# A change to a kernel

A Trainium2 kernel in raw Bass. Each change is traced through the code before it is run; then its result is given, and at the end why.

## The inputs

The reference program's inputs, by name, type and shape:

~~~text
L0_attn_emb: float32 [4, 1024, 128]
L0_attn_Wa_w: float32 [8, 128, 128]
L0_attn_Wa_b: float32 [8, 128]
L0_attn_Wb_w: float32 [8, 128, 128]
L0_attn_Wb_b: float32 [8, 128]
L0_attn_C_w: float32 [8, 128, 128]
L0_attn_C_b: float32 [8, 128]
L0_attn_D_w: float32 [128, 128]
L0_attn_D_b: float32 [128]
L0_attn_Wout_w: float32 [128, 128]
L0_attn_Wout_b: float32 [128]
L0_attn_hn_g: float32 [8, 128]
L0_attn_hn_b: float32 [8, 128]
L0_attn_head_w: float32 [8]
L0_attn_ffn1_w: float32 [512, 128]
L0_attn_ffn1_b: float32 [512]
L0_attn_ffn2_w: float32 [128, 512]
L0_attn_ffn2_b: float32 [128]
L0_attn_proj_w: float32 [128, 128]
L0_attn_proj_b: float32 [128]
L0_attn_norm_g: float32 [128]
L0_attn_norm_b: float32 [128]
L0_ffn_Wfc_s: float32 [128, 512]
L0_ffn_bfc_s: float32 [512]
L0_ffn_Wproj_s: float32 [512, 128]
L0_ffn_bproj_s: float32 [128]
L0_ffn_Wr: float32 [128, 8]
L0_ffn_Wfc: float32 [8, 128, 512]
L0_ffn_bfc: float32 [8, 512]
L0_ffn_Wproj: float32 [8, 512, 128]
L0_ffn_bproj: float32 [8, 128]
L1_attn_Wq: float32 [128, 128]
L1_attn_bq: float32 [128]
L1_attn_Wk: float32 [128, 128]
L1_attn_bk: float32 [128]
L1_attn_Wv: float32 [128, 128]
L1_attn_bv: float32 [128]
L1_attn_Wo: float32 [128, 128]
L1_attn_bo: float32 [128]
L1_ffn_W1: float32 [512, 128]
L1_ffn_b1: float32 [512]
L1_ffn_W2: float32 [128, 512]
L1_ffn_b2: float32 [128]
~~~

## The kernel

This version passes the check below. Parts that the changes do not touch are left out, as marked.

~~~python
from contextlib import ExitStack
import concourse.bass as bass
from concourse import mybir
F32 = mybir.dt.float32
F32R = mybir.dt.float32r
F16 = mybir.dt.float16
U32 = mybir.dt.uint32
I32 = mybir.dt.int32
ACT = mybir.ActivationFunctionType
ALU = mybir.AluOpType
AX_X = mybir.AxisListType.X
P = 128
EPS = 1e-5
class Steps:
    def __init__(self, eng, sem, apart):
        self.apart = apart
        self.eng, self.sem, self.total, self.turn, self.n = eng, sem, 0, 0, 0
    def done(self, ins):
        ins.then_inc(self.sem, 1)
        self.n += 1
    def wait(self):
        self.eng.wait_ge(self.sem, self.total + self.turn + self.n)
    def link(self, ins):
        self.done(ins)
        self.wait()
    def link_apart(self, ins):
        self.link(ins)
        self.eng.sem_inc(self.apart, 1)
# ... lines 29 to 38 left out
    def at(self, name, n, m=None):
        if m is None:
            return self.sems[name], self.run * self.totals[name] + n
        return self.sems[name][m], self.run * self.totals[name][m] + n
def macaron_kernel(nc, t):
    E = P
    TOKENS, _ = t["x"].shape
    BATCHES = 4
    TB = 4
    TW = TB * P
    TILES = TOKENS // TW
    BLOCKS = TOKENS // P
    MLPS = t["w_mlp"].shape[0]
    EXPERTS = MLPS - 1
# ... lines 53 to 57 left out
    TOP = 2
    assert TW * TILES == TOKENS and SEQ == 2 * TW
    ROWS = TOKENS
    LISTED = TOP * TOKENS // TW + EXPERTS - 1
    with ExitStack() as ctx:
        def sb(name, shape, dt=F32):
            return ctx.enter_context(nc.sbuf_tensor(name, shape, dt))
        def sem(name):
            return ctx.enter_context(nc.semaphore(name))
        bank = [ctx.enter_context(nc.psum_tensor(f"bank{n}", [P, TW], F32)) for n in range(8)]
        xs = nc.dram_tensor("xs", [TOKENS, E], F32, kind="Internal").ap()
        ys = nc.dram_tensor("ys", [LISTED * TW, E], F32, kind="Internal").ap()
        wq = nc.dram_tensor("wq", [EXPERTS, 2, P, 2 * HC * P], F32, kind="Internal").ap()
        X = sb("X", [P, BLOCKS, E])
# ... lines 72 to 74 left out
        got = sb("got", [P, 2, TOP, TB, E])
        stage = got[:].rearrange("p a k b e -> p a (k b e)")
        spare_all = sb("spare_all", [P, 8, TW])
# ... lines 78 to 88 left out
        at = [0]
# ... lines 90 to 95 left out
        rows = sb("rows_sb", [P, t["rows"].shape[0]])
        woutb_row, projb_row, ng_row, nb_row = (rows[:, P * n:P * n + P] for n in range(4))
        head_w = rows[:, 8 * P:8 * P + NH]
        ident = sb("ident", [P, P])
# ... lines 100 to 105 left out
        block_no = sb("block_no", [P, LISTED, EXPERTS])
# ... lines 107 to 111 left out
        before = sb("before", [P, P])
# ... lines 113 to 120 left out
        xT_all = sb("xT", [P, TILES, TW])
        xT = xT_all[:, 0]
        hid = sb("hid", [P, HC, TW])
        hid_hi = sb("hid_hi", [P, 2 * HC, TW], F32R)
        hid_lo = sb("hid_lo", [P, 2 * HC, TW], F32R)
        xh = sb("xh", [P, 2, TW], F32R)
        xl = sb("xl", [P, 2, TW], F32R)
        x_hi, x_lo = xh[:, 0], xl[:, 0]
        acc = sb("acc", [P, TW])
        part = sb("part", [P, TW])
        gate_b = sb("gate_b", [P, 2, TW])
        c_dma = sem("weights_loaded")
        x_dma = [sem(f"x_loaded_{n}") for n in range(3)]
        const_ready = sem("const_ready")
        phase_done = sem("phase_done")
        stored = sem("stored")
        dve_steps_sem, pool_steps_sem, act_steps_sem = sem("dve_step"), sem("pool_step"), sem("act_step")
# ... lines 138 to 143 stand in the diff
        def turn(pe, out, src):
            for b in range(TB):
                ins = nc.tensor.transpose(out[:, b * P:(b + 1) * P], src(b), ident[:])
# ... lines 147 to 150 left out
        XIN, YOUT = 4, 4
        xin = spare_all[:, 0:XIN].rearrange("p a (b e) -> p a b e", b=TB)
        y_out = spare_all[:, XIN:XIN + YOUT]
# ... lines 154 to 157 left out
        top, top_at = (sb(k, [P, TOP, BLOCKS]) for k in ("top", "top_at"))
# ... lines 159 to 161 left out
        at_place = gate_b[:, 1].rearrange("p (k n e) -> p k n e", k=TOP, e=EXPERTS)
        lead = sb("lead", [P, BLOCKS])
        half_tanh = sb("half_tanh", [P, BLOCKS])
        gain_of = sb("gain_of", [P, TOP, BLOCKS])
        pick = sb("pick", [P, TOP, BLOCKS, EXPERTS])
        picks_r = sb("picks_r", [P, BLOCKS * EXPERTS], F32R)
        newly, upto, base = (a.rearrange("p n e -> p (n e)").rearrange("p (e n) -> p e n", e=EXPERTS) for a in for_while[5:])
        place = sb("place", [P, BLOCKS, EXPERTS])
        spot_f, spot_n, spot_hi, spot_lo = (sb(k, [P, TOP * BLOCKS]) for k in ("spot_f", "spot_n", "spot_hi", "spot_lo"))
        COLUMNS = LISTED * TB
        UNITS = TOP * TILES
# ... lines 173 to 175 left out
        row_f, row_over, row_free = (sb(k, [P, COLUMNS]) for k in ("row_f", "row_over", "row_free"))
        list_row = sb("list_row", [P, COLUMNS], U32)
        y_slots = sb("y_slots", [P, TOP, BLOCKS], U32)
# ... lines 179 to 184 stand in the diff
        is_of = sb("is_of", [P, LISTED, EXPERTS])
        tab_f = sb("tab_f", [P, LISTED])
        tab = sb("tab", [P, LISTED], I32)
        wide = sb("wide", [P, LISTED, HC, EXPERTS])
        b_up_of = sb("b_up_of", [P, LISTED, HC])
        b_dn_of = sb("b_dn_of", [P, LISTED])
        shared_in = sem("shared_in")
        raw_in = [sem(f"raw_in_{n}") for n in range(2)]
        wq_stored = [sem(f"wq_stored_{n}") for n in range(WRING)]
        w_hi_ready, w_lo_ready = sem("w_hi_ready"), sem("w_lo_ready")
        NBLK = TILES + LISTED
        STEPS = NBLK * HC
        SHARED = TILES * HC
        LAG, SHARED_LAG = HC, HC - 1
        RING = 2 * HC
        TAIL = 2 * HC
        assert HC == 4
        moe_totals = dict(
# ... lines 203 to 213 stand in the diff
        FIRST_MARKS = 2 * HC
        ROWS_AT = FIRST_MARKS + 2 * (UNITS - 1) // 3 + 2
        def units_at(n):
# ... lines 217 to 229 left out
        def down_at(n):
            m = n - SHARED_LAG
            return m if 0 <= m < SHARED else n - LAG if SHARED + LAG <= n < STEPS + LAG else None
        def hi_by_dve(n):
            return n >= SHARED and n % HC == 1
        def moe_pe(pe, s, first):
# ... lines 236 to 251 left out
            def add_marks(u):
                pe.wait_ge(*s.at("marked", u + 1))
                for m in range(TB):
                    ins = nc.tensor.matmul(bank[6][:, TW - COLUMNS:], marks_lo[:, u % 2, m], marks_hi[:, u % 2, m],
                                           start=(u == 0 and m == 0), stop=(u == UNITS - 1 and m == TB - 1), skip_group_check=True)
                ins.then_inc(s["marks_in"], 1)
            def take(j):
                pe.wait_ge(*s.at("xin_in", 16 * TB * (j // XIN + 1), j % XIN))
                if j > 0:
                    pe.wait_ge(*s.at("x_lo_ready", j))
                turn(pe, bank[7], lambda b: xin[:, j % XIN, b]).then_inc(s["taken"], 1)
            def up(n):
# ... lines 264 to 267 left out
                if j >= 0 and c == 0:
                    pe.wait_ge(*s.at("x_lo_ready", j + 1))
                    pe.wait_ge(*s.at("up_in", 16 * (j // WRING + 1), j % WRING))
                if ups_before(n) > 0:
                    pe.wait_ge(*s.at("gelu_done", ups_before(n)))
                if j < 0:
                    nc.tensor.matmul(out[:], w_shared[:, 0, c * P:(c + 1) * P], xT_all[:, k], start=True, stop=True).then_inc(s["up_done"], 1)
# ... lines 275 to 277 left out
                nc.tensor.matmul(out[:], w_up(j, 0, c), xl[:, j % 2], start=False, stop=True).then_inc(s["up_done"], 1)
            def down(n):
# ... lines 280 to 283 left out
                if j < 0:
                    pe.wait_ge(*s.at("gelu_done", n + 1))
# ... lines 286 to 290 left out
                pe.wait_ge(*s.at("lo_done", n - SHARED + 1))
# ... lines 292 to 322 left out
            for n in range(HC, STEPS + TAIL):
# ... lines 324 to 326 left out
        def moe_act(act, s, first):
# ... lines 328 to 340 left out
            def take(j):
                act.wait_ge(*s.at("taken", j + 1))
                if j >= 2:
                    act.wait_ge(*s.at("up_done", (TILES + j - 1) * HC))
                nc.scalar.copy(xh[:, j % 2], bank[7][:]).then_inc(s["x_hi_ready"], 1)
            def gelu(n):
                k, c = n // HC, n % HC
                if k == TILES and c == 0:
                    act.wait_ge(*s.at("table_ready", 2))
                act.wait_ge(*s.at("up_done", n + 1))
                if HC <= n < SHARED + HC:
                    act.wait_ge(*s.at("down_done", n - HC + 1))
                if n >= SHARED + HC:
                    act.wait_ge(*s.at("lo_done", n - SHARED - HC + 1))
                if n >= SHARED + RING:
                    act.wait_ge(*s.at("down_done", n - RING + 1))
                bias = b_up[:, c:c + 1] if k < TILES else b_up_of[:, k - TILES, c:c + 1]
                if n >= SHARED and not hi_by_dve(n):
                    nc.scalar.activation(hid_hi[:, n % RING], bank[up_bank(n)][:], ACT.Gelu_apprx_tanh, bias=bias)
                nc.scalar.activation(hid[:, n % HC], bank[up_bank(n)][:], ACT.Gelu_apprx_tanh, bias=bias).then_inc(s["gelu_done"], 1)
            def step(n):
# ... lines 362 to 364 left out
                if n < STEPS:
# ... lines 366 to 375 left out
            for n in range(STEPS + TAIL):
                step(n)
                if first and weights_at(n) is not None:
                    split_weights(weights_at(n))
# ... lines 380 to 385 stand in the diff
                   allow_small_or_imprecise_dtypes=True).then_inc(const_ready, 1)
            g.iota(free_row[:], [[0, 1]], base=-TOKENS // 2, channel_multiplier=TOKENS // P,
                   allow_small_or_imprecise_dtypes=True).then_inc(const_ready, 1)
            steps.link(g.memset(not_first[:], 1.0))
            g.memset(not_first[:, :, 0:1], 0.0).then_inc(const_ready, 1)
        def moe_pool(pool, steps, s, first):
# ... lines 392 to 397 left out
            def fetch_rows(j):
                if j == 0:
                    pool.wait_ge(*s.at("rows_ready", 1))
                    pool.wait_ge(*s.at("xn_stored", 16 * TILES))
                if j >= XIN:
                    pool.wait_ge(*s.at("taken", j - XIN + 1))
                pool.wait_ge(*s.at("up_done", HC * (TILES + j - 3) + 2))
# ... lines 405 to 410 left out
                find_rstd(i)
            if first:
                late_consts(g, steps)
# ... lines 414 to 430 stand in the diff
            nc.gpsimd.indirect_dma_start(out=rows_of(i, ring)[:, k, b], out_offset=None, in_=ys,
                                         in_offset=bass.IndirectOffsetOnAxis(ap=y_slots[:, k, n:n + 1], axis=0))\
                .then_inc(s["fetched"][i % ring], 16)
        def moe_combine(dve, steps, s, i, ring):
            v = nc.vector
            dve.wait_ge(*s.at("fetched", 16 * TOP * TB * (i // ring + 1), i % ring))
            for k in range(TOP):
                for b in range(TB):
                    n = i * TB + b
                    ins = v.scalar_tensor_tensor(X[:, n], rows_of(i, ring)[:, k, b], gain_of[:, k, n:n + 1], X[:, n], ALU.mult, ALU.add)
                steps.link(ins)
            dve.sem_inc(s["combined"], 1)
        def moe_dve(dve, steps, s, first):
# ... lines 444 to 453 left out
            def normalize(i):
                dve.wait_ge(*s.at("rstd_ready", i + 1))
                for n in range(i * TB, (i + 1) * TB):
                    ins = v.tensor_scalar(xn_all[:, n], X[:, n], mv_all[:, n, 0:1], rstd_all[:, n:n + 1], ALU.subtract, ALU.mult)
                ins.then_inc(s["xn_ready"], 1)
            def route():
                by_token = bank[2][:, 0:BLOCKS * EXPERTS].rearrange("p (n e) -> p n e", e=EXPERTS)
                of_rank = lambda a: a.unsqueeze(2).broadcast_to([P, BLOCKS, EXPERTS])
                fall = falling[:].unsqueeze(1).broadcast_to([P, BLOCKS, EXPERTS])
                dve.wait_ge(*s.at("logits_in", TILES))
                for k in range(TOP):
                    of = by_token if k == 0 else rest
                    steps.link(v.tensor_reduce(top[:, k], of, AX_X, ALU.max))
                    steps.link(v.tensor_tensor(equal, of, of_rank(top[:, k]), ALU.is_equal))
                    steps.link(v.tensor_tensor(ranked, equal, fall, ALU.mult))
                    steps.link(v.tensor_reduce(top_at[:, k], ranked, AX_X, ALU.max))
# ... lines 470 to 474 left out
                v.tensor_tensor(lead[:], top[:, 0], top[:, 1], ALU.subtract).then_inc(s["lead_ready"], 1)
            def find_spots():
                W = BLOCKS * EXPERTS
                flat = lambda a: a.rearrange("p e n -> p (e n)")
                along = lambda a: a.unsqueeze(2).broadcast_to([P, EXPERTS, BLOCKS])
# ... lines 480 to 482 left out
                steps.done(v.tensor_tensor(base, upto, newly, ALU.subtract))
                steps.link(v.tensor_tensor(over[:], upto[:, :, BLOCKS - 1:BLOCKS].broadcast_to([P, EXPERTS, TILES]), block_starts[:], ALU.is_gt))
                steps.link(v.tensor_reduce(blocks_of[:], over[:], AX_X, ALU.add))
                steps.link(v.tensor_tensor_scan(ends[:], every[:, 0:EXPERTS], blocks_of[:], 0.0, ALU.mult, ALU.add))
                steps.link(v.tensor_tensor(begins[:], ends[:], blocks_of[:], ALU.subtract))
                steps.link(v.scalar_tensor_tensor(upto, along(begins[:]), float(TW), base, ALU.mult, ALU.add))
                steps.link(v.tensor_tensor(place[:], bank[6][:, W:].rearrange("p (n e) -> p n e", e=EXPERTS),
                                           upto.rearrange("p e n -> p n e"), ALU.add))
                steps.link(v.tensor_tensor(at_place, pick[:], place[:].unsqueeze(1).broadcast_to([P, TOP, BLOCKS, EXPERTS]), ALU.mult))
                steps.link(v.tensor_reduce(spot_f[:].rearrange("p (k n) -> p k n", k=TOP), at_place, AX_X, ALU.add))
# ... lines 493 to 495 left out
                steps.link(v.scalar_tensor_tensor(spot_lo[:], spot_hi[:], -float(P), spot_f[:], ALU.mult, ALU.add))
                v.tensor_copy(y_slots[:].rearrange("p k n -> p (k n)"), spot_f[:]).then_inc(s["spots_ready"], 1)
# ... lines 498 to 506 left out
            def keep_rows():
                dve.wait_ge(*s.at("marks_in", UNITS))
                marks = bank[6][:, TW - COLUMNS:]
                steps.done(v.tensor_scalar(row_over[:], marks, 0.0, None, ALU.is_gt))
                steps.link(v.tensor_scalar(row_free[:], marks, 0.0, free_row[:, 0:1], ALU.is_equal, ALU.mult))
                steps.link(v.scalar_tensor_tensor(row_f[:], marks, float(TOKENS // 2), row_over[:], ALU.add, ALU.subtract))
                steps.link(v.tensor_tensor(row_f[:], row_f[:], row_free[:], ALU.add))
                v.tensor_copy(list_row[:], row_f[:]).then_inc(s["rows_ready"], 1)
            def find_experts():
                by_block = [P, LISTED, EXPERTS]
                steps.link(v.tensor_tensor(past[:], block_no[:], ends[:].unsqueeze(1).broadcast_to(by_block), ALU.is_ge))
                steps.link(v.tensor_reduce(expert_of[:], past[:], AX_X, ALU.add))
                steps.done(v.tensor_tensor(is_of[:], expert_no[:].unsqueeze(1).broadcast_to(by_block),
# ... lines 520 to 525 stand in the diff
                for c in range(HC):
                    ins = v.tensor_tensor(wide[:, :, c], is_of[:], up_of[:, c].unsqueeze(1).broadcast_to(by_block), ALU.mult)
                steps.link(ins)
                steps.link(v.tensor_reduce(b_up_of[:], wide[:], AX_X, ALU.add))
                steps.link(v.tensor_tensor(past[:], is_of[:], b_dn[:, 1:].unsqueeze(1).broadcast_to(by_block), ALU.mult))
                v.tensor_reduce(b_dn_of[:], past[:], AX_X, ALU.add).then_inc(s["table_ready"], 1)
# ... lines 532 to 535 left out
            def split_weights(m):
                dve.wait_ge(w_hi_ready, m + 1)
                dst = wr[:, m % WRING]
                v.tensor_tensor(dst[:, :, 1], halves(stage[:, m % 2]), dst[:, :, 0].bitcast(F32), ALU.subtract).then_inc(w_lo_ready, 1)
            def rest_of_x(j):
                dve.wait_ge(*s.at("x_hi_ready", j + 1))
                if j >= 2:
                    dve.wait_ge(*s.at("up_done", (TILES + j - 1) * HC))
                v.tensor_tensor(xl[:, j % 2], bank[7][:], xh[:, j % 2].bitcast(F32), ALU.subtract).then_inc(s["x_lo_ready"], 1)
            def split_hidden(n):
                dve.wait_ge(*s.at("gelu_done", n + 1))
# ... lines 547 to 549 left out
                v.tensor_tensor(hid_lo[:, q], hid[:, n % HC], hid_hi[:, q].bitcast(F32), ALU.subtract).then_inc(s["lo_done"], 1)
            def evict(k):
# ... lines 552 to 554 left out
                if k == TILES:
                    dve.wait_ge(*s.at("table_ready", 2))
                v.tensor_scalar(y_f[k % 2], bank[3 + k % 2][:], b_dn_of[:, k - TILES:k - TILES + 1], None, ALU.add)\
                    .then_inc(s["evicted"], 1)
            def finish(k):
# ... lines 560 to 563 left out
                else:
                    j = k - TILES
                    if j >= YOUT:
                        dve.wait_ge(*s.at("y_stored", 16 * (j // YOUT), j % YOUT))
                    v.tensor_copy(y_out[:, j % YOUT], bank[5][:]).then_inc(s["finished"], 1)
            def step(n):
# ... lines 570 to 574 left out
                if SHARED <= n < STEPS:
# ... lines 576 to 601 left out
            if first:
                dve.wait_ge(const_ready, CONSTS)
            find_spots()
            for n in range(HC, STEPS + TAIL):
# ... lines 606 to 609 left out
                    split_weights(weights_at(n))
                for u in units_at(n):
                    mark(u)
                if n == ROWS_AT - 3:
# ... lines 614 to 619 stand in the diff
            sp.wait_ge(*s.at("xn_ready", i + 1))
            sp.dma_start(xs[i * TW:(i + 1) * TW].rearrange("(b p) e -> p b e", p=P), xn_all[:, i * TB:(i + 1) * TB])\
                .then_inc(s["xn_stored"], 16)
        def moe_sp(sp, s, first):
            if not first:
                for i in range(TILES):
                    store_xn(sp, s, i)
            sp.wait_ge(*s.at("table_ready", 1))
            if first:
                for m in range(WRING):
                    sp.wait_ge(wq_stored[m], 32 * len(range(m, EXPERTS, WRING)))
            def load_up(j):
                if j >= WRING:
                    sp.wait_ge(*s.at("up_done", (TILES + j - WRING + 1) * HC))
                e = sp.value_load(tab[0:1, j:j + 1], min_val=0, max_val=EXPERTS - 1)
                sp.dma_start(wr[:, j % WRING, 0].rearrange("p l n -> p (l n)").bitcast(F32),
                             wq[bass.ds(e, 1), 0].rearrange("a p n -> p (a n)")).then_inc(s["up_in"][j % WRING], 16)
            def load_dn(j):
                if j >= WRING:
                    sp.wait_ge(*s.at("down_done", (TILES + j - WRING + 1) * HC))
                e = sp.value_load(tab[0:1, j:j + 1], min_val=0, max_val=EXPERTS - 1)
                sp.dma_start(wr[:, j % WRING, 1].rearrange("p l n -> p (l n)").bitcast(F32),
                             wq[bass.ds(e, 1), 1].rearrange("a p n -> p (a n)")).then_inc(s["dn_in"][j % WRING], 16)
            def store_y(j):
                sp.wait_ge(*s.at("finished", TILES + j + 1))
                sp.dma_start(ys[j * TW:(j + 1) * TW].rearrange("(b p) e -> p b e", p=P),
                             y_out[:, j % YOUT].rearrange("p (b e) -> p b e", b=TB)).then_inc(s["y_stored"][j % YOUT], 16)
# ... lines 647 to 649 left out
            for j in range(LISTED + 3):
                if j + 2 < LISTED:
                    load_up(j + 2)
                if 2 <= j + 1 < LISTED:
# ... lines 654 to 663 left out
        def setup_pe_at(pe, piece):
            if piece == 1:
                pe.wait_ge(setup_dve, 1)
                nc.tensor.matmul(bank[6][:, 0:P], head_bias[:].broadcast_to([P, P]), wout, start=True, stop=True).then_inc(setup_pe, 1)
# ... lines 668 to 676 left out
        def setup_dve_at(dve, steps, piece):
# ... lines 678 to 693 left out
            if piece in (2, 3):
# ... lines 695 to 697 left out
                v.tensor_tensor(half, half, bank[6][:], ALU.subtract).then_inc(setup_dve, 1)
            if piece == 4:
# ... lines 700 to 705 left out
                v.tensor_reduce(mags2[:, 1:2], scratch, AX_X, ALU.add).then_inc(setup_dve, 1)
# ... lines 707 to 745 left out
        def mix_sems():
            return {k: sem(f"mix_{k}") for k in (
# ... lines 748 to 759 left out
        def mix_pe(pe, s):
# ... lines 761 to 779 left out
            def project_head(q):
                i, h = divmod(q, NH)
                if h == 0:
                    pe.wait_ge(s["x_lo_ready"], i + 1)
# ... lines 784 to 798 left out
            def dx_of(i):
                pe.wait_ge(s["x_lo_ready"], i + 1)
# ... lines 801 to 805 left out
            def base(i):
# ... lines 807 to 817 left out
            def up(i, n):
                pe.wait_ge(s["uT_ready"], i + 1)
                for c in (2 * n, 2 * n + 1):
                    if c == 0 and i + 2 < TILES:
                        pe.wait_ge(s["x_lo_ready"], i + 3)
# ... lines 823 to 841 left out
            pe.wait_ge(s["rows_ready"], 1)
# ... lines 843 to 869 left out
        def mix_act(act, s):
# ... lines 871 to 904 left out
            def keep_x(i):
                act.wait_ge(s["xn_turned"], i + 1)
                nc.scalar.copy(xh[:, i % 2], bank[7][:]).then_inc(s["x_hi_ready"], 1)
# ... lines 908 to 954 left out
        def mix_pool(pool, steps, s, moe):
# ... lines 956 to 979 left out
            def add_head(q):
# ... lines 981 to 983 left out
                if q > 0:
                    pool.wait_ge(s["added"], q)
                pool.wait_ge(s["share_ready"], q + 1)
# ... lines 987 to 993 stand in the diff
                tile, before_it, two_before = mix_tiles(n)
                if 0 <= n - 3 < HEADS:
                    add_head(n - 3)
# ... lines 997 to 1002 left out
                for m in ((2 * n, 2 * n + 1) if n < FETCH_LEAD else (n + FETCH_LEAD,)):
                    if m < (TILES - 2) * TOP * TB:
                        moe_fetch(pool, moe, 2 + m // (TOP * TB), m % (TOP * TB), FETCHED)
        def mix_dve(dve, steps, s, moe):
            v = nc.vector
            def combine(i, k):
                if k == 0:
                    dve.wait_ge(*moe.at("fetched", 16 * TOP * TB * (i // FETCHED + 1), i % FETCHED))
                for b in range(TB):
                    n = i * TB + b
                    ins = v.scalar_tensor_tensor(X[:, n], rows_of(i, FETCHED)[:, k, b], gain_of[:, k, n:n + 1], X[:, n],
                                                 ALU.mult, ALU.add)
                steps.link(ins)
                if k == TOP - 1:
                    dve.sem_inc(moe["combined"], 1)
            def x_stats(i):
                for b in range(TB):
                    ins = v.bn_stats(stats[:, b], X[:, i * TB + b])
                if i > 0:
                    dve.wait_ge(s["rstd_ready"], i)
                steps.link(ins)
                for b in range(TB):
                    ins = v.bn_aggr(mv[:, b], stats[:, b])
                ins.then_inc(s["stats_ready"], 1)
            def rest_of_x(i):
                dve.wait_ge(s["x_hi_ready"], i + 1)
                v.tensor_tensor(xl[:, i % 2], bank[7][:], xh[:, i % 2].bitcast(F32), ALU.subtract).then_inc(s["x_lo_ready"], 1)
# ... lines 1030 to 1048 left out
            def carry_head(q):
                i, h = divmod(q, NH)
                if i % 2 == 0:
                    dve.wait_ge(s["hs_ready"], q + 1)
                    steps.done(v.tensor_copy(carry[:, h:h + 1], hs[:, q % 2, TW - 1:TW]))
# ... lines 1054 to 1075 left out
            def u_of(i):
                dve.wait_ge(s["un_ready"], i + 1)
                steps.link(v.tensor_tensor(u[:], u[:], ng_row.unsqueeze(1).broadcast_to([P, TB, P]), ALU.mult))
                v.tensor_tensor(u[:], u[:], z[i % 2], ALU.add).then_inc(s["u_ready"], 1)
            def add_to_x(i):
# ... lines 1081 to 1086 stand in the diff
            for k in range(2):
                ins = v.tensor_copy(mix_hi[:, k], rows_at[k])
            steps.link(ins)
            for k in range(2):
                ins = v.scalar_tensor_tensor(mix_rows[:, k].rearrange("r (b e) -> r b e", e=P),
                                             rows_at[k].unsqueeze(1).broadcast_to([2, TB, P]), ident[0:2, 1:2],
                                             mix_hi[:, k].bitcast(F32).unsqueeze(1).broadcast_to([2, TB, P]), ALU.mult, ALU.subtract)
            ins.then_inc(s["rows_ready"], 1)
# ... lines 1095 to 1103 stand in the diff
                tile, before_it, two_before = mix_tiles(n)
                add_at = 1 if n < NH else 0
                if phase in (add_at, add_at + 1) and n // NH + 1 < TILES:
                    combine(tile + 1, phase - add_at)
                if phase == H_AT and two_before is not None:
# ... lines 1109 to 1120 left out
                if phase == add_at + 1 and n // NH + 1 < TILES:
                    x_stats(tile + 1)
# ... lines 1123 to 1127 left out
            dve.sem_inc(phase_done, 1)
# ... lines 1129 to 1131 left out
        assert HALF == TW and TB == 4
        ADD_ROWS, STATS_1, TURN_1, UP_1, DOWN_1, BACK_1, TURN_LA, VK, QS, CHUNK_0 = range(10)
        KEEP_Y, OUT, NORM_3, TURN_3, UP_3, DOWN_3, BACK_3 = range(CHUNK_0 + TB, CHUNK_0 + TB + 7)
        BEATS = TB * (TILES - 1) + BACK_3 + 1
        def tile_at(beat, lag):
            i, rest = divmod(beat - lag, TB)
            return i if rest == 0 and 0 <= i < TILES else None
        def chunk_at(beat):
            g = beat - CHUNK_0
# ... lines 1141 to 1149 left out
        bias_rows = hid_hi[0:2, 0:4]
        bias_hi = hid_hi[0:2, 4]
        bias_sign = hid_hi[0:2, 5, 0:P]
# ... lines 1153 to 1158 left out
        ff_yT = [got[:, 0, 0].rearrange("p b e -> p (b e)"), None, got[:, 0, 1].rearrange("p b e -> p (b e)")]
# ... lines 1160 to 1162 left out
        def l1_sems():
            ln = ("stats_ready", "rstd_ready", "xn_ready", "xn_turned")
            ff = ("x_hi", "x_lo", "up_in", "up_out", "down_in", "down_out", "back_in", "tile_done")
            s = {k: [sem(f"l1_{k}_{n}") for n in range(3)] for k in ln}
            s |= {k: [sem(f"l1_{k}_0"), None, sem(f"l1_{k}_2")] for k in ff}
            return s | {k: sem(f"la_{k}") for k in (
# ... lines 1169 to 1173 left out
        def l1_pe(pe, s):
# ... lines 1175 to 1198 left out
            def ff_down(i, n):
                out = bank[ff_down_bank[n]]
                if n == 0:
                    pe.wait_ge(s["up_out"][0], i * HC + 3)
                    for c in range(HC):
                        pe.wait_ge(s["lo_done"], i * HC + c + 1)
# ... lines 1205 to 1219 left out
            def by_token(out, w, row, src):
                nc.tensor.matmul(out[:], bias_sign, bias_rows[:, row], start=True, stop=False, skip_group_check=True)
# ... lines 1222 to 1250 left out
            def turn_y(g):
# ... lines 1252 to 1259 left out
                nc.tensor.matmul(blk(bank[3], b), y_tok[:, b], ident[:], start=(n == 0), stop=True,
                                 skip_group_check=True).then_inc(s["y_in"], 1)
            def out(i):
                pe.wait_ge(s["yT_out"], i + 1)
# ... lines 1264 to 1272 stand in the diff
                if g is not None:
                    sums(g)
                if here(OUT) is not None:
# ... lines 1276 to 1298 left out
                    ff_turn(here(TURN_1), 0)
                if here(TURN_LA) is not None:
                    take(here(TURN_LA), 1, bank[4])
                if here(VK) is not None:
                    project(here(VK), V)
                    project(here(VK), K)
        def l1_act(act, s):
            def normalize(i, n):
                act.wait_ge(s["rstd_ready"][n], i + 1)
                if i > 0:
                    act.wait_ge(s["xn_turned"][n], i)
                for b in range(TB):
                    ins = nc.scalar.activation(ln_xn[n][:, b], X[:, i * TB + b], ACT.Identity, bias=ln_shift[n][:, b:b + 1],
# ... lines 1312 to 1345 left out
            for beat in range(BEATS):
                here = lambda lag: tile_at(beat, lag)
# ... lines 1348 to 1366 left out
                if here(DOWN_1) is not None:
                    keep_down(here(DOWN_1), 0)
                if here(TURN_1) is not None:
                    keep_x(here(TURN_1), 0)
                if here(TURN_LA) is not None:
                    keep_x(here(TURN_LA), 1)
                if here(VK) is not None:
                    keep_projection(here(VK), V)
                    keep_projection(here(VK), K)
        def l1_pool(pool, steps, s, moe):
            g = nc.gpsimd
            def consts():
                g.memset(tri, 1.0)
                steps.link(g.memset(same_head, 1.0))
                g.affine_select(tri, tri, [[1, P]], ALU.is_ge, 0.0, base=0, channel_multiplier=-1).then_inc(s["consts"], 1)
                sh = same_head.rearrange("n (h d) -> n h d", d=HD)
                steps.link(g.affine_select(sh, sh, [[-HD, LH], [0, HD]], ALU.is_ge, 0.0, base=0, channel_multiplier=1))
                g.affine_select(sh, sh, [[HD, LH], [0, HD]], ALU.is_ge, 0.0, base=HD - 1, channel_multiplier=-1).then_inc(s["consts"], 1)
# ... lines 1385 to 1392 left out
            def products(c):
# ... lines 1394 to 1396 left out
                for h in range(2):
# ... lines 1398 to 1401 left out
                    v_of = la_tok[i % 2][V][:, b, heads].rearrange("t (h p) -> t h p", p=HD).unsqueeze(3).broadcast_to(by_head)
                    k_of = la_tok[i % 2][K][:, b, heads].rearrange("t (h n) -> t h n", n=HD).unsqueeze(2).broadcast_to(by_head)
                    g.tensor_tensor(kv[c % 2][:, h].rearrange("t (h p n) -> t h p n", p=HD, n=HD), v_of, k_of, ALU.mult)\
                        .then_inc(s["kv_ready"], 1)
# ... lines 1406 to 1411 stand in the diff
                    products(chunk_at(beat + 1))
                ahead, part_no = divmod(2 * beat + TOP * TB // 2, TOP * TB)
                if beat > STATS_1 and ahead + 1 < TILES:
                    for n in (part_no, part_no + 1):
                        moe_fetch(pool, moe, ahead + 1, n, FETCHED_WIDE)
                if here(BACK_1) is not None:
                    root(here(BACK_1), 1)
                if here(STATS_1) is not None:
                    root(here(STATS_1), 0)
# ... lines 1421 to 1427 stand in the diff
            def find_stats(i, n):
                if i > 0:
                    dve.wait_ge(s["rstd_ready"][n], i)
# ... lines 1431 to 1436 left out
            def rest_of_hidden(i):
                for c in range(HC):
                    dve.wait_ge(s["up_out"][0], i * HC + c + 1)
                    v.tensor_tensor(hid_parts[1][:, c], ff_hid[0][c], hid_parts[0][:, c].bitcast(F32), ALU.subtract)\
                        .then_inc(s["lo_done"], 1)
            def rest_of_x(i, n):
                dve.wait_ge(s["x_hi"][n], i + 1)
                v.tensor_tensor(ff_lo[n], bank[ff_turn_bank[n]][:], ff_hi[n].bitcast(F32), ALU.subtract).then_inc(s["x_lo"][n], 1)
# ... lines 1445 to 1449 left out
            def read_out(g):
# ... lines 1451 to 1457 left out
                for h in range(2):
                    heads = slice(h * HALF // HD, (h + 1) * HALF // HD)
                    q_of = la_tok[i % 2][Q][:, b, heads].rearrange("t (h n) -> t h n", n=HD).unsqueeze(2).broadcast_to(by_head)
# ... lines 1461 to 1465 left out
                v.tensor_reduce(y_tok[:, b].rearrange("t (h f) -> t h f", h=2), qz[:].rearrange("t h (f n) -> t h f n", n=HD),
                                AX_X, ALU.add).then_inc(s["y_ready"], 1)
# ... lines 1468 to 1472 left out
                v.tensor_tensor(state[:, n % 2], bank[2][:, 0:P], same_head, ALU.mult).then_inc(s["s_out"], 1)
            def add_tile(i):
                dve.wait_ge(s["o_in"], i + 1)
# ... lines 1476 to 1494 stand in the diff
                if here(BACK_1) is not None:
                    ff_add(here(BACK_1), 0)
# ... lines 1497 to 1502 stand in the diff
                if here(TURN_1) is not None:
                    rest_of_x(here(TURN_1), 0)
                if here(BACK_3) is not None:
# ... lines 1506 to 1510 left out
                if here(ADD_ROWS) is not None:
                    moe_combine(dve, steps, moe, here(ADD_ROWS), FETCHED_WIDE)
        def l1_sp(sp, s):
            x_out = t["out"].rearrange("(n p) d -> p n d", p=P)
            for i in range(TILES):
                sp.wait_ge(s["tile_done"][2], i + 1)
                sp.dma_start(x_out[:, i * TB:(i + 1) * TB], X[:, i * TB:(i + 1) * TB]).then_inc(stored, 16)
            sp.wait_ge(stored, 16 * TILES)
        moe_s = [Signals(moe_sems, moe_totals, run) for run in range(2)]
# ... lines 1520 to 1526 stand in the diff
            def load_raw(e):
                if e >= 2:
                    sp.wait_ge(w_lo_ready, e - 1)
                sp.dma_start(stage[:, e % 2], t["w_mlp"][e + 1]).then_inc(raw_in[e % 2], 16)
            def store_parts(e):
                sp.wait_ge(w_lo_ready, e + 1)
                for h in range(2):
                    sp.dma_start(wq[e, h], wr[:, e % WRING, h].rearrange("p l n -> p (l n)").bitcast(F32))\
                        .then_inc(wq_stored[e % WRING], 16)
            sp.dma_start(X[:, 0:TB], x_in[:, 0:TB]).then_inc(x_dma[0], 16)
            sp.dma_start(cols[:], t["cols"]).then_inc(cols_dma, 16)
            sp.dma_start(X[:, TB:4 * TB], x_in[:, TB:4 * TB]).then_inc(x_dma[1], 16)
            sp.dma_start(X[:, 4 * TB:BLOCKS], x_in[:, 4 * TB:]).then_inc(x_dma[2], 16)
            sp.dma_start(w_shared[:].rearrange("p h n -> p (h n)"), t["w_mlp"][0]).then_inc(shared_in, 16)
            load_raw(0)
            load_raw(1)
            sp.dma_start(rows[:], t["rows"].partition_broadcast(P)).then_inc(early_dma, 16)
            for dst, name in early_loads:
                sp.dma_start(dst[:], t[name]).then_inc(early_dma, 16)
            for i in range(TILES):
                store_xn(sp, moe_s[0], i)
            for e in range(2, EXPERTS):
                load_raw(e)
                store_parts(e - 2)
            store_parts(EXPERTS - 2)
# ... lines 1552 to 1557 stand in the diff
            l1_sp(sp, l1_s)
        @block.gpsimd
        def _(pool):
            steps = Steps(pool, pool_steps_sem, waits_apart)
            g = nc.gpsimd
            g.memset(neg_half[:], -0.5).then_inc(const_ready, 1)
            steps.link(g.memset(ident[:], 0.0))
            g.affine_select(ident[:], ident[:], [[-1, P]], ALU.not_equal, 1.0, base=0, channel_multiplier=1).then_inc(const_ready, 1)
            g.iota(falling[:], [[-1, EXPERTS]], base=EXPERTS, channel_multiplier=0,
                   allow_small_or_imprecise_dtypes=True).then_inc(const_ready, 1)
            g.iota(expert_no[:], [[1, EXPERTS]], base=0, channel_multiplier=0,
                   allow_small_or_imprecise_dtypes=True).then_inc(const_ready, 1)
            g.iota(column_no[:], [[1, P]], base=0, channel_multiplier=0,
                   allow_small_or_imprecise_dtypes=True).then_inc(const_ready, 1)
            g.iota(token_no[:, 0:BLOCKS // 2], [[P, BLOCKS // 2]], base=-TOKENS // 2, channel_multiplier=1,
                   allow_small_or_imprecise_dtypes=True).then_inc(const_ready, 1)
            g.memset(ones[:], 1.0 / P).then_inc(const_ready, 1)
            g.memset(every[:], 1.0).then_inc(const_ready, 1)
# ... lines 1576 to 1586 stand in the diff
            pe.wait_ge(const_ready, CONSTS_FIRST)
            pe.wait_ge(cols_dma, 16)
            moe_pe(pe, moe_s[0], True)
            pe.wait_ge(phase_done, 1)
            pe.wait_ge(c_dma, LATE)
            mix_pe(pe, mix_s[0])
            pe.wait_ge(phase_done, 2)
            moe_pe(pe, moe_s[1], False)
            pe.wait_ge(phase_done, 3)
            l1_pe(pe, l1_s)
        @block.scalar
        def _(act):
            steps = Steps(act, act_steps_sem, waits_apart)
            act.wait_ge(cols_dma, 16)
            moe_act(act, moe_s[0], True)
            act.wait_ge(phase_done, 1)
            act.wait_ge(c_dma, LATE)
            mix_act(act, mix_s[0])
            act.wait_ge(phase_done, 2)
            moe_act(act, moe_s[1], False)
            act.wait_ge(phase_done, 3)
            l1_act(act, l1_s)
        @block.vector
        def _(dve):
            steps = Steps(dve, dve_steps_sem, waits_apart)
            dve.wait_ge(const_ready, CONSTS_FIRST)
            dve.wait_ge(cols_dma, 16)
            moe_dve(dve, steps, moe_s[0], True)
            dve.wait_ge(phase_done, 1)
            dve.wait_ge(c_dma, LATE)
            mix_dve(dve, steps, mix_s[0], moe_s[0])
            dve.wait_ge(phase_done, 2)
            moe_dve(dve, steps, moe_s[1], False)
            dve.wait_ge(phase_done, 3)
            l1_dve(dve, steps, l1_s, moe_s[1])
def kernel(**inputs):
# ... lines 1623 to 1634 left out
    laid = {
# ... lines 1636 to 1643 left out
        "rows": np.concatenate([att("Wout_b"), att("proj_b"), att("norm_g"), att("norm_b"), la("bq"), la("bk"), la("bv"), la("bo"), att("head_w")]),
# ... lines 1645 to 1652 left out
    got = run_bass_kernel_spmd(nc, [arrays], core_ids=[0]).results[0]["out_x"]
    return got.reshape(a["L0_attn_emb"].shape)
~~~

## The check

Each version is built for the chip and then run in the instruction-level simulator with its race detector on. The run must end, and the outputs must be finite and agree with the reference within bounds. A version can fail by a data race, a semaphore race, a deadlock, NaN or inf, wrong values, a read of memory that it has not written, or a refusal by the build. The simulator fills memory that was never written with NaN and refuses most reads of bytes that still belong to an earlier tile.

## Change 1, to the kernel above

~~~diff
--- before.py
+++ after.py
@@ -138,6 +138,7 @@
         waits_apart = sem("waits_apart")
         setup_pe, setup_dve = sem("setup_pe"), sem("setup_dve")
         cols_dma, early_dma = sem("cols_loaded"), sem("setup_weights_loaded")
+        ys_filled = sem("ys_filled")
         early_loads = [(t1, "w1"), (t2, "w2"), (squares, "squares")]
         late_loads = [(wa, "wa"), (wb, "wb"), (cw, "cw"), (f1, "f1"), (f2, "f2")]
         EARLY, LATE = 16 * (len(early_loads) + 1), 16 * len(late_loads)
@@ -179,6 +180,10 @@
         over = sb("over", [P, EXPERTS, TILES])
         blocks_of = sb("blocks_of", [P, EXPERTS])
         ends = sb("ends", [P, EXPERTS])
+        store_no = sb("store_no", [P, YOUT, -(-LISTED // YOUT)])
+        stores = sb("stores", [P, YOUT])
+        filled = sb("filled", [P, YOUT, -(-LISTED // YOUT)])
+        stores_of = sb("stores_of", [P, YOUT], I32)
         begins = sb("begins", [P, EXPERTS])
         past = sb("past", [P, LISTED, EXPERTS])
         expert_of = sb("expert_of", [P, LISTED])
@@ -203,11 +208,11 @@
             stats_ready=TILES, rstd_ready=TILES, xn_ready=TILES, turned=TILES, xT_ready=TILES, logits_in=TILES, picked=1,
             places_in=1, lead_ready=1, tanh_ready=1, spots_ready=1, marked=UNITS,
             marks_in=UNITS, rows_ready=1, xn_stored=16 * TILES,
-            table_ready=2, taken=LISTED, x_hi_ready=LISTED, x_lo_ready=LISTED, up_done=STEPS, gelu_done=STEPS, lo_done=STEPS - SHARED,
+            table_ready=2, stores_known=1, taken=LISTED, x_hi_ready=LISTED, x_lo_ready=LISTED, up_done=STEPS, gelu_done=STEPS, lo_done=STEPS - SHARED,
             down_done=STEPS, evicted=NBLK, back_in=NBLK, finished=NBLK, combined=TILES)
         moe_totals |= {k: [per * len(range(m, LISTED, ring)) for m in range(ring)] for k, ring, per in (
             ("xin_in", XIN, 16 * TB), ("up_in", WRING, 16), ("dn_in", WRING, 16), ("y_stored", YOUT, 16))}
-        FETCHED, FETCHED_WIDE = 2, 6
+        FETCHED, FETCHED_WIDE = 2, TILES
         moe_totals["fetched"] = [16 * TOP * TB * TILES // FETCHED] * FETCHED + [0] * (FETCHED_WIDE - FETCHED)
         moe_sems = {k: [sem(f"moe_{k}_{m}") for m in range(len(n))] if isinstance(n, list) else sem(f"moe_{k}")
                     for k, n in moe_totals.items()}
@@ -380,6 +385,8 @@
         def late_consts(g, steps):
             g.iota(block_starts[:], [[0, EXPERTS], [TW, TILES]], base=0, channel_multiplier=0,
                    allow_small_or_imprecise_dtypes=True).then_inc(const_ready, 1)
+            g.iota(store_no[:], [[1, YOUT], [YOUT, -(-LISTED // YOUT)]], base=0, channel_multiplier=0,
+                   allow_small_or_imprecise_dtypes=True).then_inc(const_ready, 1)
             g.iota(block_no[:], [[1, LISTED], [0, EXPERTS]], base=0, channel_multiplier=0,
                    allow_small_or_imprecise_dtypes=True).then_inc(const_ready, 1)
             g.iota(token_no[:, BLOCKS // 2:], [[P, BLOCKS // 2]], base=1, channel_multiplier=1,
@@ -414,17 +421,24 @@
             for j in range(LISTED):
                 fetch_rows(j)
         def rows_of(i, ring):
-            if ring == FETCHED:
-                return got[:, i % ring]
+            if i < FETCHED or ring == FETCHED:
+                return got[:, i % FETCHED]
             units = wr[:].rearrange("p r h l n -> p (r h l) n").bitcast(F32)
-            return units[:, 2 * (i % ring):2 * (i % ring) + 2].rearrange("p k (b e) -> p k b e", b=TB)
+            at = 2 * (i - FETCHED)
+            return units[:, at:at + 2].rearrange("p k (b e) -> p k b e", b=TB)
+        LEAST = TOP * TILES
+        def moe_rows_stored(pool, s):
+            pool.wait_ge(*s.at("stores_known", 1))
+            for m in range(YOUT):
+                most = s.at("y_stored", 16 * len(range(m, LISTED, YOUT)), m)[1]
+                count = pool.value_load(stores_of[0:1, m:m + 1], min_val=s.at("y_stored", 16 * (LEAST // YOUT), m)[1], max_val=most)
+                pool.wait_ge(s["y_stored"][m], count)
+                pool.sem_inc(waits_apart, 1)
         def moe_fetch(pool, s, i, part_no, ring):
             k, b = part_no // TB, part_no % TB
             if part_no == 0:
                 if i == 0:
-                    pool.wait_ge(*s.at("spots_ready", 1))
-                    for m in range(YOUT):
-                        pool.wait_ge(*s.at("y_stored", 16 * len(range(m, LISTED, YOUT)), m))
+                    moe_rows_stored(pool, s)
                 if i >= ring:
                     pool.wait_ge(*s.at("combined", i - ring + 1))
             n = i * TB + b
@@ -520,6 +534,13 @@
                                            expert_of[:].unsqueeze(2).broadcast_to(by_block), ALU.is_equal))
                 steps.link(v.tensor_scalar(tab_f[:], expert_of[:], float(EXPERTS - 1), None, ALU.min))
                 v.tensor_copy(tab[:], tab_f[:]).then_inc(s["table_ready"], 1)
+            def find_stores():
+                last = ends[:, EXPERTS - 1:EXPERTS].unsqueeze(2).broadcast_to([P, YOUT, -(-LISTED // YOUT)])
+                steps.link(v.tensor_tensor(filled[:], last, store_no[:], ALU.is_gt))
+                steps.link(v.tensor_reduce(stores[:], filled[:], AX_X, ALU.add))
+                for m in range(YOUT):
+                    ins = v.tensor_scalar(stores_of[:, m:m + 1], stores[:, m:m + 1], 16.0, float(s.at("y_stored", 0, m)[1]), ALU.mult, ALU.add)
+                ins.then_inc(s["stores_known"], 1)
             def find_biases():
                 by_block = [P, LISTED, EXPERTS]
                 up_of = b_up[:, HC:].rearrange("p (e c) -> p c e", c=HC)
@@ -614,6 +635,7 @@
                     find_experts()
                 if n == ROWS_AT + 2:
                     find_biases()
+                    find_stores()
             dve.wait_ge(*s.at("finished", NBLK))
             dve.sem_inc(phase_done, 1)
         def store_xn(sp, s, i):
@@ -987,7 +1009,7 @@
                 g.tensor_tensor(z[i % 2], z[i % 2], share[:, q % 2], ALU.add).then_inc(s["added"], 1)
             for n in range(2 * TOP * TB):
                 moe_fetch(pool, moe, n // (TOP * TB), n % (TOP * TB), FETCHED)
-                if n == TOP * TB - 1:
+                if n == TOP * TB + TB - 1:
                     x_root(0)
             for n in range(MIX_SLOTS):
                 phase = n % NH
@@ -1081,6 +1103,9 @@
                 dve.wait_ge(s["y_in"], i + 1)
                 tile = X[:, i * TB:(i + 1) * TB]
                 v.tensor_tensor(tile, bank[6][:].rearrange("p (b e) -> p b e", b=TB), tile, ALU.add).then_inc(s["tile_done"], 1)
+            combine(0, 0)
+            combine(0, 1)
+            x_stats(0)
             steps.link(v.memset(no_carry[:], 0.0))
             rows_at = (zrow[0:2], projb_row[0:2])
             v.tensor_scalar(mix_sign, ident[0:2, 1:2].broadcast_to([2, P]), 2.0, -1.0, ALU.mult, ALU.add)
@@ -1095,9 +1120,6 @@
             dve.wait_ge(s["w_hi_ready"], 3)
             for w, parts in ((wa[:], wa_parts), (wb[:], wb_parts), (dw, dw_parts)):
                 v.tensor_tensor(parts[1], w, parts[0].bitcast(F32), ALU.subtract).then_inc(s["w_lo_ready"], 1)
-            combine(0, 0)
-            combine(0, 1)
-            x_stats(0)
             rest_of_x(0)
             for n in range(MIX_SLOTS):
                 phase = n % NH
@@ -1264,9 +1286,10 @@
                 if i > 0:
                     pe.wait_ge(s["up_out"][2], (i - 1) * HC + 3)
                 by_token(bank[5], wo, 3, yT_la).then_inc(s["o_in"], 1)
-            pe.wait_ge(s["consts"], 2)
-            pe.wait_ge(s["rows_ready"], 1)
             for beat in range(BEATS):
+                if beat == VK:
+                    pe.wait_ge(s["consts"], 2)
+                    pe.wait_ge(s["rows_ready"], 1)
                 g = chunk_at(beat)
                 here = lambda lag: tile_at(beat, lag)
                 turned = chunk_at(beat - 1)
@@ -1406,6 +1429,9 @@
             consts()
             for n in range(TOP * TB):
                 moe_fetch(pool, moe, 0, n, FETCHED_WIDE)
+            for n in range(TB):
+                moe_fetch(pool, moe, 1, n, FETCHED_WIDE)
+            pool.wait_ge(phase_done, 3)
             for beat in range(BEATS):
                 here = lambda lag: tile_at(beat, lag)
                 if chunk_at(beat + 1) is not None:
@@ -1421,7 +1447,7 @@
                 if here(OUT) is not None:
                     root(here(OUT), 2)
                 if beat == STATS_1:
-                    for n in range(TOP * TB):
+                    for n in range(TB, TOP * TB):
                         moe_fetch(pool, moe, 1, n, FETCHED_WIDE)
         def l1_dve(dve, steps, s, moe):
             v = nc.vector
@@ -1476,19 +1502,21 @@
                 tile = X[:, i * TB:(i + 1) * TB].rearrange("p b e -> p (b e)")
                 v.tensor_tensor(tile, bank[5][:], tile, ALU.add).then_inc(s["la_done"], 1)
                 dve.wait_ge(s["la_done"], i + 1)
-            rows4 = rows[0:2, 4 * P:8 * P].rearrange("r (k e) -> r k e", e=P)
-            hi4 = bias_hi.rearrange("r (k e) -> r k e", e=P)
-            steps.link(v.tensor_copy(bias_hi, rows[0:2, 4 * P:8 * P]))
-            v.tensor_scalar(bias_sign, ident[0:2, 1:2].broadcast_to([2, P]), 2.0, -1.0, ALU.mult, ALU.add)
-            for k in range(4):
-                ins = v.scalar_tensor_tensor(bias_rows[:, k].rearrange("r (b e) -> r b e", e=P),
-                                             rows4[:, k:k + 1].broadcast_to([2, TB, P]), ident[0:2, 1:2],
-                                             hi4[:, k:k + 1].bitcast(F32).broadcast_to([2, TB, P]), ALU.mult, ALU.subtract)
-            ins.then_inc(s["rows_ready"], 1)
-            dve.wait_ge(s["consts"], 2)
+            def keep_biases():
+                rows4 = rows[0:2, 4 * P:8 * P].rearrange("r (k e) -> r k e", e=P)
+                hi4 = bias_hi.rearrange("r (k e) -> r k e", e=P)
+                steps.link(v.tensor_copy(bias_hi, rows[0:2, 4 * P:8 * P]))
+                v.tensor_scalar(bias_sign, ident[0:2, 1:2].broadcast_to([2, P]), 2.0, -1.0, ALU.mult, ALU.add)
+                for k in range(4):
+                    ins = v.scalar_tensor_tensor(bias_rows[:, k].rearrange("r (b e) -> r b e", e=P),
+                                                 rows4[:, k:k + 1].broadcast_to([2, TB, P]), ident[0:2, 1:2],
+                                                 hi4[:, k:k + 1].bitcast(F32).broadcast_to([2, TB, P]), ALU.mult, ALU.subtract)
+                ins.then_inc(s["rows_ready"], 1)
             for beat in range(BEATS):
                 g = chunk_at(beat)
                 here = lambda lag: tile_at(beat, lag)
+                if beat == CHUNK_0:
+                    dve.wait_ge(s["consts"], 2)
                 if g is not None:
                     read_out(g)
                     keep_state(g)
@@ -1497,6 +1525,8 @@
                     find_stats(here(BACK_1), 1)
                 if here(STATS_1) is not None:
                     find_stats(here(STATS_1), 0)
+                if beat == STATS_1:
+                    keep_biases()
                 if here(OUT) is not None:
                     add_tile(here(OUT))
                     find_stats(here(OUT), 2)
@@ -1520,7 +1550,7 @@
         mix_s = [mix_sems()]
         l1_s = l1_sems()
         block = ctx.enter_context(nc.Block())
-        CONSTS_FIRST, CONSTS = 9, 14
+        CONSTS_FIRST, CONSTS = 9, 15
         @block.sync
         def _(sp):
             x_in = t["x"].rearrange("(n p) d -> p n d", p=P)
@@ -1552,6 +1582,8 @@
             store_parts(EXPERTS - 1)
             for dst, name in late_loads:
                 sp.dma_start(dst[:], t[name]).then_inc(c_dma, 16)
+            sp.dma_start(ys[LEAST * TW:], t["x"][0:(LISTED - LEAST) * TW]).then_inc(ys_filled, 16)
+            sp.wait_ge(ys_filled, 16)
             moe_sp(sp, moe_s[0], True)
             sp.wait_ge(phase_done, 2)
             moe_sp(sp, moe_s[1], False)
@@ -1576,11 +1608,9 @@
             pool.wait_ge(const_ready, 8)
             g.affine_select(before[:], every[:], [[1, P]], ALU.is_ge, 0.0, base=-1, channel_multiplier=-1).then_inc(const_ready, 1)
             moe_pool(pool, steps, moe_s[0], True)
-            pool.wait_ge(phase_done, 1)
             mix_pool(pool, steps, mix_s[0], moe_s[0])
             pool.wait_ge(phase_done, 2)
             moe_pool(pool, steps, moe_s[1], False)
-            pool.wait_ge(phase_done, 3)
             l1_pool(pool, steps, l1_s, moe_s[1])
         @block.tensor
         def _(pe):
~~~

### Trace

1. Hunks in order.
 - Semaphore `ys_filled` is new.
 - Tiles `store_no`, `stores`, `filled`, `stores_of` (I32) are new.
 - `stores_known=1` is added, and `FETCHED_WIDE` goes from 6 to `TILES`.
 - One more iota in `late_consts`; `CONSTS` goes from 14 to 15.
 - With `FETCHED_WIDE`, `rows_of` now puts tiles 0 and 1 in `got` and later ones in `wr`.
 - `moe_rows_stored` replaces the waits on `spots_ready` and on every `y_stored`.
 - `find_stores` is added on DVE.
 - `x_root(0)` moves to n = 11; `combine(0, ...)` and `x_stats(0)` move earlier in `mix_dve`.
 - In l1 the PE and DVE waits on `consts` move into the beats; `keep_biases` moves to beat `STATS_1`.
 - l1 pool fetches tile 0 and half of tile 1 before its `phase_done` 3 wait.
 - SP fills `ys[LEAST * TW:]`.
 - Pool's `phase_done` 1 wait goes.

2. Sizes. `bank[6][:, W:]` must hold BLOCKS * EXPERTS columns in 512, with W the same product. BATCHES = 4 at 2 tiles each gives TILES 8 and BLOCKS 32, so W = 256 and EXPERTS = 8. LISTED = 16 + 7 = 23, LEAST = 16, COLUMNS = 92. `y_stored` totals are 96, 96, 96, 80.

3. Constants. The early increments are neg_half, ident, falling, expert_no, column_no, token_no, ones, every, before: 9. The late ones were 5 and are now 6. 9 + 6 = 15 agrees, and DVE's `dve.wait_ge(const_ready, CONSTS)` precedes `find_spots`, hence `find_stores`. `store_no[m, q]` is m + 4q, up to 23.

4. `find_stores`. `ends` was linked in `find_spots`. With 20 filled blocks each slot counts 5, giving 80 plus the run's base. With 23, slot 3 counts 3, 7, 11, 15, 19: 5, its total. The value 23 at m = 3, q = 5 is never below 23, so no overcount. Both intermediates are linked; the last write increments `stores_known`. The sum of rounded-up expert loads is at least 16, so `min_val` at 16 * 4 holds. Values are small integers, exact in fp32.

5. Could the runtime wait be met by the wrong store? Within a slot, `finish` for j waits for `16 * (j // YOUT)` before rewriting `y_out`, and `store_y(j)` follows `finished`. So one store per slot is in flight, and 80 means the first five of that slot. That wait is unambiguous inside a run.

6. `rows_of` in `wr`. Tile 2 gets units 0 and 1; tile 7 gets units 10 and 11. The old ring of 6 also needed 12 units, so the range fits. Semaphores 2 to 7 have base 0; 0 and 1 have base 16 * 2 * 4 * 8 / 2 = 512. `moe_combine` waits base + 128, which matches 8 gathers of 16. No tile reaches `i >= ring`.

7. `got` written early, run 0. `stage` is the same memory. SP waits for `w_lo_ready` of every expert in `store_parts` before `moe_sp`, so any `y_stored` count follows the last split. In run 1 mix has combined all tiles before `phase_done` 2. In l1 `ff_yT[0]` is `got[:, 0, 0]`, first written from tile 0 data that depends on its combine. The other l1 users of `got` stand in lines left out.

8. Early pool work. `consts()` now runs during the second MoE. Where `tri` and `same_head` live is left out, so nothing is concluded. `x_root(0)` sits at n = 11, after tile 0's 8 gathers, which `combine(0, ...)` needs; no cycle. In l1, tile 1's remaining gathers go out at beat 1 and its combine is at beat 4. The biases are produced at beat 1, before PE's wait at beat VK = 7; the `consts` increments come before any fetch, so neither moved wait blocks its producer.

9. The removed waits. The old text waited for `16 * len(range(m, LISTED, YOUT))` on every slot, so all 23 stores had landed before any gather. The new wait stops at the filled count. With 16 * 512 = 8192 picks over 8 experts, 23 blocks are reached only when rounding leaves the maximum waste; about 20 is typical, leaving j = 20, 21, 22 unwaited by Pool. Who else waits for them? `finish` waits at most `16 * (22 // 4)` = 80 on slot 2, the store of j = 18. No printed line waits for the last store of slots 0 to 2 in run 0. `dve.wait_ge(finished, NBLK)` covers only the DVE copy into `y_out`, not the DMA reading it.

10. What touches those bytes next? In run 1 `finish` guards only `if j >= YOUT`; for j = 0 it does `v.tensor_copy(y_out[:, 0], bank[5][:])` with no `y_stored` wait. The run 0 store of j = 20 reads `y_out[:, 0]`. Formerly Pool's full wait, the gathers, `fetched`, `combine` and `phase_done` ordered the two. Now that chain reaches only the filled count. SP issues the run 1 work later, but issue is not completion: the Trainium skill's DMA page says two DMAs are unordered without the completion semaphore. The tail of `moe_sp` is partly left out, so a wait there cannot be excluded, but none is printed.

11. The same gap in DRAM. The gather names `in_=ys`, whole, while SP's stores of blocks past the filled count are still writing `ys`. The actual indices stay below the filled rows, so real bytes do not clash; a checker that takes the named tensor's extent sees a gather and a store with nothing between. The added fill `ys[LEAST * TW:]` matters precisely if the extent is taken as read. The fill itself is closed by `sp.wait_ge(ys_filled, 16)` before any store.

12. WAW on `ys` between runs: run 1's store of j = 20 follows `finish(28)`, which waits base 96 + 80 on slot 0, above everything from run 0. Closed. Space grows by about 420 bytes a partition; four semaphores are added. Neither sum can be formed fully from the print.

13. Forecast. Counts, indices and fetch placement hold. The removed full-store wait leaves the trailing stores' reads of `y_out` (and writes of `ys`) unordered against later accesses on printed lines, whenever fewer than 23 blocks are filled. The likely first failure is a data race; a wait in an unseen SP line, together with index-accurate gather tracking, would let it pass.

Verdict before the run: it fails with a data race (chance of passing: 40 in 100).

### Result

The version failed with a data race.

~~~text
RaceCondition: Single-core race (core 0)
WRITE(spare_all) without proper synchronization with prior op READ(spare_all) that updates moe_y_stored_0 to 96, but this WRITE only waited on moe_y_stored_0 >= 80. The prior op is SDMA packets on HWDGE queue of SP (qSPDynamicHW) engines 0,1,2,3,4,5,6,7,8,9,10,11,12,13,14,15 (#112 on engine 0).
Prior Instruction I-897 :  SP DMACopy wait:S[moe_finished]>=29 out=[dt.float32@ys_set+1310720:[[128, 128], [16384, 4], [1, 128]]] in=[dt.float32@spare_all_set+2048:[[4096, 128], [128, 4], [1, 128]]] queue=qSPDynamicHW mode=Copy oob_is_err=True cce_op=AluOpType.bypass single_packet=False ant_dge_precooked=True  update:S[moe_y_stored_0]+=16
Current Instruction I-13540 : DVE TensorScalarPtr wait:S[mix_ab_out]>=2 out=[dt.float32@spare_all_set+2048:[[4096, 128], [1, 512]]] in=[dt.float32@spare_all_set:[[4096, 128], [1, 512]], dt.float32@no_carry_set:[[1, 128], [1, 1]], dt.float32@spare_all_set+1024:[[4096, 128], [1, 512]]] op0=AluOpType.mult reverse0=False op1=AluOpType.add reverse1=False apply_transpose=False is_tensor_scalar_addr=False is_scalar_tensor_tensor=True is_tensor_tensor_scan=True negate_second_output=False  update:S[mix_hs_ready]++1
~~~

## Trying a fix

Steps 9 and 10 found it: prior I-897 is the store of j = 20 (`finished` 29), taking `moe_y_stored_0` to 96; 80 was waited. The next writer is mix's scan, though, before run 1. All four full counts are needed before `phase_done`, leaving Pool's early gathers.

~~~diff
--- before.py
+++ after.py
@@ -638,4 +638,6 @@
                     find_stores()
             dve.wait_ge(*s.at("finished", NBLK))
+            for m in range(YOUT):
+                dve.wait_ge(*s.at("y_stored", 16 * len(range(m, LISTED, YOUT)), m))
             dve.sem_inc(phase_done, 1)
         def store_xn(sp, s, i):
~~~

DVE now sees 96, 96, 96, 80 plus the run's base before `phase_done`, so mix, run 1 and l1 all follow the last reads of `y_out`. Every store depends on `finished` and SP work before that phase end, so no cycle appears. Pool may still gather at the filled count. Left: the placement of `tri` and `same_head`, filled during the second MoE, and gathers beside trailing stores of `ys`. Passing is likelier than not. Chance of passing: 77 in 100.

The patched version passed the check.

The pass confirms that the four full counts, waited by DVE before `phase_done`, order the pair; the patched version was not run on a chip. It adds more order than the reported pair needs, which is slot 0's full count before mix's scan: PE, ACT and DVE now start the next phase after the trailing stores, an overlap given up in both runs. The try's "All four full counts are needed before `phase_done`" is therefore stronger than the message shows; which other lines write `y_out` in mix and l1 is left out. The forecast's "mix, run 1 and l1 all follow" is too wide: Pool enters mix, and starts l1's constants and early gathers, without waiting for `phase_done`.

## Why change 1 failed

The rule is the message's: a compute write must wait for the earlier DMA read's completion. Before the change, Pool's full wait on slot 0 reached DVE through `fetched` and `combine`. With 21 or more blocks filled, the new wait on slot 0 would also have been for 96, so the message points to at most 20 filled.

On a chip this pair likely harms no output: block 20 is past the filled blocks, and the gathers index only filled places.

The trace in hindsight. The forecast was right. Steps 9 and 10 decided it.

Step 10, "What touches those bytes next? In run 1", is false: the mix phase's scan writes them first, in code left out.

Step 12, "about 420 bytes", is false: 96 + 16 + 96 + 16 = 224.

Step 7, "The other l1 users of `got` stand in lines left out", is false for one of them: the printed line that places `ff_yT[0]` also places `ff_yT[2]` in `got[:, 0, 1]`.

Step 9's "about 20 is typical" was a guess; that DVE had not waited for slot 0's full count points only to at most 20 filled here. Step 11's doubt is settled for the checker only: the patched version still lets Pool's gathers run beside trailing stores to `ys`. Step 13's unseen SP wait did not order the pair.

To carry over. When a wait for all DMA stores is narrowed to the ones whose data is needed, list every later writer of the stores' source buffer, and every later access to the bytes they write, that relied on the full wait, and find the line that still waits for the dropped stores.
